# A change to a kernel

A Trainium2 kernel in raw Bass. Each change is traced through the code before it is run; then its result is given, and at the end why.

## The inputs

The reference program's inputs, by name, type and shape:

~~~text
x: float32 [2, 1024, 256]
ctx_1024: float32 [2, 64, 256]
mask_BxS2_bf1: bool [2, 64]
mask_SxS2_bk1: bool [1024, 64]
mask_BxSxS2_ik1: int32 [2, 1024, 64]
g_xattn: float32 [4]
g_ffn: float32 [4]
L0_xattn_Wq: float32 [256, 256]
L0_xattn_bq: float32 [256]
L0_xattn_Wk: float32 [256, 256]
L0_xattn_bk: float32 [256]
L0_xattn_Wv: float32 [256, 256]
L0_xattn_bv: float32 [256]
L0_xattn_Wo: float32 [256, 256]
L0_xattn_bo: float32 [256]
L0_xattn_gamma: float32 [256]
L0_xattn_beta: float32 [256]
L0_ffn_Wr: float32 [256, 8]
L0_ffn_br: float32 [8]
L0_ffn_W1: float32 [8, 256, 1024]
L0_ffn_b1: float32 [8, 1024]
L0_ffn_W2: float32 [8, 1024, 256]
L0_ffn_b2: float32 [8, 256]
L1_xattn_Wq: float32 [256, 256]
L1_xattn_bq: float32 [256]
L1_xattn_Wk: float32 [256, 256]
L1_xattn_bk: float32 [256]
L1_xattn_Wv: float32 [256, 256]
L1_xattn_bv: float32 [256]
L1_xattn_Wo: float32 [256, 256]
L1_xattn_bo: float32 [256]
L1_ffn_Wg: float32 [8, 256, 1024]
L1_ffn_Wu: float32 [8, 256, 1024]
L1_ffn_Wd: float32 [8, 1024, 256]
L2_xattn_Wq: float32 [256, 256]
L2_xattn_Wk: float32 [256, 256]
L2_xattn_Wv: float32 [256, 256]
L2_xattn_wq_h: float32 [256, 16]
L2_xattn_bq_h: float32 [16]
L2_xattn_wk_h: float32 [256, 16]
L2_xattn_bk_h: float32 [16]
L2_xattn_wv_h: float32 [256, 16]
L2_xattn_bv_h: float32 [16]
L2_xattn_Wo: float32 [256, 256]
L2_ffn_router_w: float32 [8, 256]
L2_ffn_w1: float32 [8, 256, 1024]
L2_ffn_b1: float32 [8, 1024]
L2_ffn_w2: float32 [8, 1024, 256]
L2_ffn_b2: float32 [8, 256]
L3_xattn_wq_kernel: float32 [256, 256]
L3_xattn_wq_bias: float32 [256]
L3_xattn_wk_kernel: float32 [256, 256]
L3_xattn_wk_bias: float32 [256]
L3_xattn_wv_kernel: float32 [256, 256]
L3_xattn_wv_bias: float32 [256]
L3_xattn_wo_kernel: float32 [256, 256]
L3_xattn_wo_bias: float32 [256]
L3_ffn_gate_w: float32 [256, 8]
L3_ffn_gate_b: float32 [8]
L3_ffn_w1: float32 [8, 256, 1024]
L3_ffn_b1: float32 [8, 1024]
L3_ffn_w2: float32 [8, 1024, 256]
L3_ffn_b2: float32 [8, 256]
~~~

## The kernel

This version passes the check below. Parts that the changes do not touch are left out, as marked.

~~~python
from contextlib import ExitStack
import numpy as np
import concourse.bass as bass
from concourse import mybir
ALU = mybir.AluOpType
ACT = mybir.ActivationFunctionType
AX = mybir.AxisListType
F32 = mybir.dt.float32
F32R = mybir.dt.float32r
BF16 = mybir.dt.bfloat16
U8 = mybir.dt.uint8
I32 = mybir.dt.int32
U32 = mybir.dt.uint32
P = 128
B, SEQ, D = 2, 1024, 256
S2 = 64
# ... lines 17 to 22 left out
NG = NT // GROUP
H, HD = 16, 16
HC = P // HD
PAIRS = H // 2
STRIPS = 2
SP_ROWS, SP_HEADS, SP_PAIRS = P // STRIPS, HC // STRIPS, HC // STRIPS // 2
VC = 2 * HD + 2
E = 8
F = 1024
FC = F // P
# ... lines 33 to 44 left out
W_OPS = {n: i for i, n in enumerate(("11", "12", "22", "S1", "S3", "S2", "S4"))}
PRODUCTS = {1: ("11", "11"), 2: ("12", "21"), 3: ("S4", "22"), 4: ("22", "T4"), 5: ("S1", "T1"), 6: ("S2", "T2"), 7: ("S3", "T3")}
# ... lines 47 to 49 left out
ITEMS = {0: T // 256 + E - 1, 2: E, 3: E}
# ... lines 51 to 58 left out
def build(nc, a, out, subs):
    with ExitStack() as ctx:
        def sb(name, shape, dt=F32, stack=ctx):
            return stack.enter_context(nc.sbuf_tensor(name, shape, dt))
# ... lines 63 to 75 left out
        gates = sb("gates", [P, 8])
# ... lines 77 to 81 left out
        brow = sb("brow", [P, 3, D])
        bcol = sb("bcol", [P, 4])
        mask8 = sb("mask8", [P, TB, S2], U8)
# ... lines 85 to 125 left out
        with ExitStack() as attn_mem:
            def asb(name, shape, dt=F32):
                return sb(name, shape, dt, attn_mem)
            ctxD = asb("ctxD", [P, KD, B, 2, S2])
            bmask = asb("bmask", [P, NT, S2])
            mask32 = asb("mask32", [P, NT, S2], I32)
            sc = asb("sc", [P, 2, H, S2])
# ... lines 133 to 138 left out
            kblk = sb("kblk", [P, B, KD, HC, S2], stack=mha_mem)
            vblk = sb("vblk", [P, B, PAIRS, VC], stack=mha_mem)
# ... lines 141 to 144 left out
            wh = sb("wh", [P, 3, KD, HD], stack=a2_mem)
            wqkv = sb("wqkv", [P, 3, KD, HD], stack=a2_mem)
            wo8 = sb("wo8", [P, D], stack=a2_mem)
            bh = sb("bh", [HD, 2], stack=a2_mem)
            bvh = sb("bvh", [P, HD], stack=a2_mem)
            khT = sb("khT", [HD, B, S2], stack=a2_mem)
            vh = sb("vh", [P, B, HD + 1], stack=a2_mem)
            qhT = sb("qhT", [HD, T], stack=a2_mem)
            oh8 = sb("oh8", [P, NT, HC, HD], stack=a2_mem)
# ... lines 154 to 192 left out
        in_wat, in_bias, in_mask = sem("in_wat"), sem("in_bias"), sem("in_mask")
# ... lines 194 to 196 left out
        tr_done, xt_done, xl_done = sem("tr_done"), sem("xt_done"), sem("xl_done")
# ... lines 198 to 205 left out
        f_up, f_hi, f_lo, f_used, f_back = (sem(f"f_{n}") for n in ("up", "hi", "lo", "used", "back"))
        p_raw = [sem("p_raw0"), sem("p_raw1")]
        p_wsum, p_whi, p_wup, p_wdown = (sem(f"p_{n}") for n in ("wsum", "whi", "wup", "wdown"))
        p_xsum, p_xhi, p_xlo = (sem(f"p_{n}") for n in ("xsum", "xhi", "xlo"))
# ... lines 210 to 213 left out
        m_ptr, m_pta, m_ptd, m_av, m_rs, m_oh, m_otr, m_ot, m_proj, m_bo = (
            sem(f"m_{n}") for n in ("ptr", "pta", "ptd", "av", "rs", "oh", "otr", "ot", "proj", "bo"))
        m_tab = sem("m_tab")
# ... lines 217 to 249 left out
        bias_at = {0: 96, 1: 160, 3: 224}
        COUNTS = {f"ffn{l}": (4 * ITEMS[l], ITEMS[l], ITEMS[l] * FC, ITEMS[l]) for l in ITEMS}
        PIECES, CHUNKS, EXPERTS = {}, {}, {}
        at = [0, 0, 0, 0]
        for name in subs:
            if name in COUNTS:
                PIECES[name], _, CHUNKS[name], EXPERTS[name] = at
                at = [x + y for x, y in zip(at, COUNTS[name])]
        LOADS, at = {}, [0, 0, 0, 0]
        for name in subs:
            if name in COUNTS:
                LOADS[name] = list(at)
                at = [x + COUNTS[name][1] for x in at]
        MOE = [l for l in (0, 2, 3) if f"ffn{l}" in subs]
        FETCHED, MC, ROW_MOVES, HOT = {}, {}, {}, {}
        for l in MOE:
            before = [b for b in MOE if b < l]
            MC[f"ffn{l}"] = sum(ITEMS[b] * FC for b in before)
# ... lines 268 to 271 left out
        WAT = {layer: i + 1 for i, layer in enumerate(l for l in (0, 1, 2, 3) if f"attn{l}" in subs)}
        MASKS = {layer: i + 1 for i, layer in enumerate(l for l in (1, 2, 3) if f"attn{l}" in subs)}
        N = {name: i for i, name in enumerate(subs)}
        @block.sync
        def _(sp):
# ... lines 277 to 296 left out
            def expert_weights(layer, e, u, pieces=range(4)):
                w1, w2 = a[f"L{layer}_w1"], a[f"L{layer}_w2"]
                for q in pieces:
                    sp.wait_ge(w_lo, PIECES[f"ffn{layer}"] + 4 * u + q + 1)
# ... lines 301 to 305 left out
            def keep_tokens(layer):
                for g in range(NG):
                    sp.wait_ge(ln_done, NT * N[f"ffn{layer}"] + GROUP * (g + 1))
# ... lines 309 to 326 left out
            def load_wat(n):
                if n > 0:
                    before = max(l for l in range(n) if f"attn{l}" in N)
                    sp.wait_ge(x_done, NT * (N[f"attn{before}"] + 1))
                for i in range(4):
                    sp.dma_start(wat[:, i, :, :], a[f"attn{n}"][i].rearrange("(k p) e -> p k e", p=P)).then_inc(in_wat, 16)
# ... lines 333 to 335 left out
            for i, n in enumerate(("bk", "bv", "bo", "gamma", "beta")):
                sp.dma_start(brow0[:, i, :], row(a["L0_xattn_" + n], D)).then_inc(in_bias, 16)
            sp.dma_start(bcol0[:, :], col(a["L0_xattn_bq"])).then_inc(in_bias, 16)
            load_moe()
            def load_vectors(layer):
                if layer == 3 and "attn1" in N:
                    sp.wait_ge(x_done, NT * (N["attn1"] + 1))
                for i, v in enumerate(("bv", "bo")):
                    sp.dma_start(brow[:, i, :], row(a[f"L{layer}_{v}"], D)).then_inc(in_bias, 16)
                for i, v in enumerate(("bq", "bk")):
                    sp.dma_start(bcol[:, KD * i:KD * (i + 1)], a[f"L{layer}_{v}"]).then_inc(in_bias, 16)
                if layer == 1:
                    sp.dma_start(mask8[:, 0:B, :], a["mask_BxS2_bf1"].rearrange("(o b) s -> o b s", o=1).to_broadcast([P, B, S2])).then_inc(in_mask, 16)
            def load_wide_mask():
                sp.dma_start(mask32[:, :, :], a["mask_BxSxS2_ik1"].rearrange("b (t p) s -> p (b t) s", p=P)).then_inc(in_mask, 16)
            def stream_ffn1():
# ... lines 352 to 356 left out
                if "ffn0" in N:
                    sp.wait_ge(w_lo, PRIMED + PIECES["ffn0"] + COUNTS["ffn0"][0])
# ... lines 359 to 367 left out
            def load_attn2(n):
# ... lines 369 to 371 left out
                sp.dma_start(bvh[:, :], row(a["L2_xattn_bv_h"], HD)).then_inc(in_a2, 16)
# ... lines 373 to 390 left out
            for layer in (2, 3):
                if f"ffn{layer}" in N:
                    sp.wait_ge(w_lo, PRIMED + PIECES[f"ffn{layer}"])
# ... lines 394 to 398 left out
                if f"ffn{layer}" in N:
# ... lines 400 to 405 left out
                sp.dma_start(out_dram[:, g * GROUP:(g + 1) * GROUP, :], xs[:, g * GROUP:(g + 1) * GROUP, :]).then_inc(out_done, 16)
            sp.wait_ge(out_done, 16 * NG)
        @block.gpsimd
        def _(pool):
            pool.memset(ident[:, :], 0.0).then_inc(const_done, 1)
            pool.memset(ones[:, :], 1.0).then_inc(const_done, 1)
            pool.memset(eps[:, :], LN_EPS).then_inc(const_done, 1)
            pool.memset(zero[:, :], 0.0).then_inc(const_done, 1)
            pool.memset(hmask[:, :], 0.25).then_inc(const_done, 1)
            pool.memset(tiny[:, :], 1e-6).then_inc(const_done, 1)
            pool.wait_ge(const_done, 6)
            pool.affine_select(out=ident[:, :], in_=ident[:, :], compare_op=ALU.not_equal, fill=1.0,
                               base=0, pattern=[[-1, P]], channel_multiplier=1).then_inc(const_done, 1)
            pool.affine_select(out=hmask[:, :], in_=hmask[:, :], compare_op=ALU.is_ge, fill=0.0,
                               base=0, pattern=[[-HD, HC]], channel_multiplier=1).then_inc(const_done, 1)
            pool.wait_ge(const_done, 8)
            pool.affine_select(out=hmask[:, :], in_=hmask[:, :], compare_op=ALU.is_ge, fill=0.0,
                               base=HD - 1, pattern=[[HD, HC]], channel_multiplier=-1).then_inc(const_done, 1)
            pool.memset(ones_b[:, :], 1.0).then_inc(const_done, 1)
            pool.memset(tri[:, :], 1.0).then_inc(const_done, 1)
            pool.iota(desc[:, :], pattern=[[-1, E]], base=E, channel_multiplier=0, allow_small_or_imprecise_dtypes=True).then_inc(const_done, 1)
            pool.iota(first_row[:, :], pattern=[[SLOTS, E]], base=-1, channel_multiplier=0, allow_small_or_imprecise_dtypes=True).then_inc(const_done, 1)
            pool.iota(steps[:, :], pattern=[[IR[0], E]], base=0, channel_multiplier=0, allow_small_or_imprecise_dtypes=True).then_inc(const_done, 1)
            pool.iota(item_no[:, :], pattern=[[1, NT]], base=0, channel_multiplier=0, allow_small_or_imprecise_dtypes=True).then_inc(const_done, 1)
            pool.iota(lane[:, :], pattern=[[1, P]], base=0, channel_multiplier=0).then_inc(const_done, 1)
            pool.iota(tile_no[:, :], pattern=[[1, MAX_TILES]], base=0, channel_multiplier=0).then_inc(const_done, 1)
            pool.iota(token_code[:, :, :].rearrange("p c t -> p (c t)"), pattern=[[P, 2 * NT]], base=-2 * T, channel_multiplier=0, allow_small_or_imprecise_dtypes=True).then_inc(const_done, 1)
            pool.iota(own_lane[:, :], pattern=[[0, 1]], base=0, channel_multiplier=1, allow_small_or_imprecise_dtypes=True).then_inc(const_done, 1)
            pool.wait_ge(const_done, 19)
            pool.memset(steps[:, 0:1], -1.0).then_inc(const_done, 1)
            pool.affine_select(out=tri[:, :], in_=tri[:, :], compare_op=ALU.is_ge, fill=0.0,
                               base=0, pattern=[[1, P]], channel_multiplier=-1).then_inc(const_done, 1)
            pool.memset(primer[:, 5:6], 0.0).then_inc(y_out, PRIMED)
            for s in range(2):
                pool.dma_start(primer[0:1, 3 + s:4 + s], a["g_ffn"].rearrange("(o n) -> o n", o=1)[:, s:s + 1]).then_inc(y_st[s], 16)
            pool.memset(primer[:, 0:1], 0.0).then_inc(w_lo, PRIMED)
            pool.memset(primer[:, 2:3], 0.0).then_inc(f_used, 1)
            pool.wait_ge(in_bias, bias_at[0])
            pool.wait_ge(gates_done, 1)
            pool.tensor_scalar(nbcol0[:, :], bcol0[:, :], -1.0, None, ALU.mult).then_inc(a0_beta, 1)
            pool.tensor_scalar(brow0[:, 3:5, :], brow0[:, 3:5, :], gates[:, 0:1], None, ALU.mult).then_inc(a0_beta, 1)
            pool.wait_ge(a0_beta, 2)
            for i in range(NT):
# ... lines 449 to 464 stand in the diff
                    pool.tensor_tensor(sc[:, j, :, :], sc[:, j, :, :], smax[:, j, :].unsqueeze(2).to_broadcast([P, H, S2]),
                                       ALU.subtract).then_inc(m_sub, 1)
                def output_bias(i):
                    pool.tensor_tensor(xs[:, i, :], xs[:, i, :], brow[:, 2, :], ALU.add).then_inc(m_bo, 1)
                for j in range(2):
                    subtract(j, j)
                pool.wait_ge(ln_done, NT * (n + 1))
                for j in range(2):
                    output_bias(j)
                for i in range(2, NT, 2):
                    for j in range(2):
                        subtract(i + j, j)
                    for j in range(2):
                        output_bias(i + j)
            def ffn1(n):
                def high(out_, in_, shape):
                    return pool.tensor_tensor(out_, in_, zero[:, :].to_broadcast(shape), ALU.add)
                def unit(u, z, start=False):
                    pool.wait_ge(p_raw[z], 48 if start else 24 * (u - z) + 48)
                    raw, (hi, lo), (d_hi, d_lo) = raw_up[z], pair_up[z], pair_down[z]
                    pool.tensor_tensor(w_sums[:, 0, :, :], raw[:, :, 0, 1, :], raw[:, :, 1, 1, :], ALU.add).then_inc(p_wsum, 1)
                    pool.tensor_tensor(w_sums[:, 1, :, :], raw[:, :, 0, 0, :], raw[:, :, 0, 1, :], ALU.subtract).then_inc(p_wsum, 1)
                    pool.wait_ge(p_wsum, 4 * u + 1)
                    pool.tensor_tensor(w_sums[:, 2, :, :], w_sums[:, 0, :, :], raw[:, :, 0, 0, :], ALU.subtract).then_inc(p_wsum, 1)
                    if not start:
                        pool.wait_ge(p_up, 24 * (u - 1))
                    for k in range(KD):
                        high(hi[:, k, :, :], raw[:, :, k, 0, :], [P, 2, P]).then_inc(p_whi, 1)
                    high(hi[:, 2, :, :], raw[:, :, 1, 1, :], [P, 2, P]).then_inc(p_whi, 1)
                    pool.wait_ge(p_wsum, 4 * u + 3)
                    pool.tensor_tensor(w_sums[:, 3, :, :], raw[:, :, 1, 0, :], w_sums[:, 2, :, :], ALU.subtract).then_inc(p_wsum, 1)
                    for k in range(KD):
                        pool.wait_ge(p_whi, 5 * u + k + 1)
                        pool.tensor_tensor(lo[:, k, :, :], raw[:, :, k, 0, :], hi[:, k, :, :].bitcast(F32), ALU.subtract).then_inc(p_wup, 1)
                    pool.wait_ge(p_whi, 5 * u + 3)
                    pool.tensor_tensor(lo[:, 2, :, :], raw[:, :, 1, 1, :], hi[:, 2, :, :].bitcast(F32), ALU.subtract).then_inc(p_wup, 1)
                    pool.wait_ge(p_wsum, 4 * u + 4)
                    high(hi[:, 3:7, :, :], w_sums[:, :, :, :], [P, 4, 2, P]).then_inc(p_whi, 1)
                    pool.wait_ge(p_whi, 5 * u + 4)
                    pool.tensor_tensor(lo[:, 3:7, :, :], w_sums[:, :, :, :], hi[:, 3:7, :, :].bitcast(F32), ALU.subtract).then_inc(p_wup, 1)
                    if not start:
                        pool.wait_ge(p_down, 4 * (u - 1))
                    high(d_hi, raw_down[z], [P, 2, D]).then_inc(p_whi, 1)
                    pool.wait_ge(p_whi, 5 * u + 5)
                    pool.wait_ge(p_wup, 4 * (u + 1))
# ... lines 510 to 516 stand in the diff
                with pool.Fori(2, UNITS, 2) as u:
                    for z in range(2):
                        unit(u + z, z)
            def moe(layer):
                name = f"ffn{layer}"
                nth, items, tiles, on_pool = MOE.index(layer), ITEMS[layer], IR[layer] // P, not LOW_ON_VECTOR[layer]
                def lower(u, q):
                    pool.wait_ge(w_hi, PIECES[name] + 4 * u + q + 1)
                    pool.tensor_tensor(wlo[:, u % 2, q, :], wraw[:, q, :], whi[:, u % 2, q, :].bitcast(F32), ALU.subtract).then_inc(w_lo, 1)
                def gather(e):
                    if e >= 2:
                        pool.wait_ge(x_tr, EXPERTS[name] + e - 1)
                    for j in range(tiles):
                        pool.indirect_dma_start(out=x_row[:, e % 2, j, :], out_offset=None, in_=x_tok,
                                                in_offset=bass.IndirectOffsetOnAxis(ap=x_idx[:, e * tiles + j:e * tiles + j + 1], axis=0),
                                                bounds_check=T - 1, oob_is_err=False).then_inc(x_in[e % 2], 16)
                def scatter(e):
                    pool.wait_ge(y_copied, EXPERTS[name] + e + 1)
                    for j in range(tiles):
                        pool.indirect_dma_start(out=y_tok[layer],
                                                out_offset=bass.IndirectOffsetOnAxis(ap=y_idx[:, e * tiles + j:e * tiles + j + 1], axis=0),
                                                in_=y_row[:, e % 2, j, :], in_offset=None,
                                                bounds_check=TOPK[layer] * T - 1, oob_is_err=False).then_inc(y_st[e % 2], 16)
                if on_pool:
                    for q in range(4):
                        lower(0, q)
                if layer > 0:
                    pool.wait_ge(zeroed, 1 + 16 * 3)
                pool.wait_ge(ln_kept, 16 * NG * (nth + 1))
                pool.wait_ge(r_idx, nth + 1)
                gather(0)
                gather(1)
                for e in range(items):
                    low = on_pool and e + 1 < items
                    if low:
                        lower(e + 1, 0)
                    if e + 2 < items:
                        gather(e + 2)
                    if low:
                        lower(e + 1, 1)
                        lower(e + 1, 2)
                    if e > 0:
# ... lines 559 to 564 stand in the diff
            if "attn1" in N:
                mha(1, 0, N["attn1"])
            if "ffn1" in N:
                ffn1(N["ffn1"])
            if "attn2" in N:
                pool.wait_ge(x_done, NT * N["attn2"])
                for r in range(2):
                    pool.tensor_copy(ctxD[:, :, :, r, :], ctxT[:, :, :].rearrange("p k (b s) -> p k b s", b=B)).then_inc(a2_pool, 1)
                pool.memset(vh[:, :, HD:HD + 1], 1.0).then_inc(a2_pool, 1)
            if "ffn2" in N:
                moe(2)
            if "attn3" in N:
                mha(3, 1, N["attn3"])
            if "ffn3" in N:
                moe(3)
        @block.tensor
        def _(pe):
            def mm(out_, lhsT, rhs, start, stop):
                return pe.matmul(out_, lhsT, rhs, start=start, stop=stop)
            filler = ident[:, :].bitcast(BF16)
            def fill(bank, count):
                for _ in range(count):
                    pe.matmul(ps[:, bank, 0:2 * P], filler[:, 0:P], filler, start=True, stop=True)
            def turn_norm(n, wide=False, after=None):
                for g in range(NG):
                    pe.wait_ge(ln_done, NT * n + GROUP * (g + 1))
                    if g >= 2 and not wide:
                        pe.wait_ge(xt_done, NG * n + g - 1)
                    for t in range(GROUP):
                        for k in range(KD):
                            last = pe.transpose(ps[:, (g if wide else g % 2) * 2 + k, t * P:(t + 1) * P],
                                                lnx[:, g * GROUP + t, k * P:(k + 1) * P], ident[:, :])
                    last.then_inc(tr_done, 1)
                    if after and g >= 1:
                        after(g - 1)
                if after:
                    after(NG - 1)
            def turn_group(n, g):
                bank = TURN_BANK[n][g]
                pe.wait_ge(ln_done, NT * n + GROUP * (g + 1))
                if g >= 2:
                    pe.wait_ge(xt_done, NG * n + g - 1)
                for t in range(GROUP):
# ... lines 608 to 610 left out
                last.then_inc(tr_done, 1)
# ... lines 612 to 628 left out
            def attn0():
                def turn(g):
# ... lines 631 to 637 left out
                    last.then_inc(tr_done, 1)
# ... lines 639 to 661 left out
                        for c in range(KD):
                            last = mm(o, q_o[:, c, t * P:(t + 1) * P], wat[:, 3, c, :], False, c == KD - 1)
                    last.then_inc(a0_proj, 1)
                turn(0)
                turn(1)
                pe.wait_ge(in_wat, 64)
                query(0)
                pe.wait_ge(ctxT_done, 1)
                for i in (0, 1):
                    for k in range(KD):
                        last = mm(ps[:, 6, i * D:(i + 1) * D], ctxT[:, k, :], wat[:, 1 + i, k, :], k == 0, k == KD - 1)
                last.then_inc(a0_kv, 1)
                turn(2)
                turn(3)
                fill(7, 16)
                pe.wait_ge(a0_k, 2)
                for b in range(B):
                    r = slice(b * S2, (b + 1) * S2)
                    for k in range(KD):
                        mm(ps[:, 7 - b, k * D:(k + 1) * D], k0[r, k * P:(k + 1) * P], v0[r, :], True, True)
                pe.wait_ge(xt_done, NG)
                for b in range(B):
                    r = slice(b * S2, (b + 1) * S2)
                    for k in range(KD):
                        last = mm(ps[:, 4 + b, k:k + 1], k0[r, k * P:(k + 1) * P], ones[r, :], True, True)
                last.then_inc(a0_num, 1)
                query(1)
                pe.wait_ge(in_bias, bias_at[0])
                pe.wait_ge(a0_kvcopy, 2)
                for s in range(NG):
                    numerator(s)
                    if s + 2 < NG:
                        query(s + 2)
                    fill(7, 22)
                    project(s)
                for g in range(NG):
                    if g >= 2:
                        fill(3, 20)
                    turn_group(1, g)
                    if g > 0:
                        logits_group(0, 1, g - 1)
                logits_group(0, 1, NG - 1)
            attn0()
# ... lines 705 to 711 stand in the diff
                for b in range(B):
                    for k in range(KD):
                        last = mm(ps[:, 5, b * D:(b + 1) * D], ctxD[:, k, b, :, :], wat[:, 2, k, :], k == 0, k == KD - 1)
                last.then_inc(m_kv, 1)
                pe.wait_ge(x_done, NT * n - 4)
                fill(0, 30)
                pe.wait_ge(y_copied, EXPERTS[name] + ITEMS[layer - 1])
                turn_group(n, 0)
                pe.wait_ge(m_kblk, 8 * (m + 1))
                pe.wait_ge(m_tab, 5 * (m + 1))
                turn_group(n, 1)
                base = NT * m
                def query(i):
                    for c in range(KD):
                        for k in range(KD):
                            last = mm(ps[:, 0, c * P:(c + 1) * P], wat[:, 0, k, c * P:(c + 1) * P], xT[:, k, bass.ts(i, P)], k == 0, k == KD - 1)
                    last.then_inc(m_q, 1)
                def scores(i, first=False):
                    pe.wait_ge(m_qt, 2 * (base + i + 1))
                    if not first:
                        pe.wait_ge(m_min, base + i)
                    for c in range(KD):
                        for r in range(STRIPS):
                            d = slice(r * SP_ROWS, (r + 1) * SP_ROWS)
                            last = mm(ps[:, 1 + r, c * D:(c + 1) * D], qt[d, 0, c, :],
                                      kblk[d, i // TB, c, r * SP_HEADS:(r + 1) * SP_HEADS, :], True, True)
                            if c == KD - 1:
                                last.then_inc(m_s, 1)
                def turn_probs(i, j):
                    pe.wait_ge(m_exp, base + i + 1)
                    for q in range(PAIRS):
                        last = pe.transpose(ps[:, 3 + q // 4, (q % 4) * P:(q % 4 + 1) * P], sc[:, j, 2 * q:2 * q + 2, :], ident[:, :])
                    last.then_inc(m_ptr, 1)
                def values(i):
                    pe.wait_ge(m_pta, base + i + 1)
                    pe.wait_ge(m_ptd, base + i + 1)
                    for q in range(PAIRS):
                        r, c = q // (KD * SP_PAIRS), q // SP_PAIRS % KD
                        v = c * (PAIRS // KD) + r * SP_PAIRS + q % SP_PAIRS
                        last = mm(ps[:, 5, v * VC:(v + 1) * VC], pt[:, q, :], vblk[:, i // TB, v, :], True, True)
                    last.then_inc(m_av, 1)
                def turn_heads(i):
# ... lines 754 to 797 left out
            def ffn1(n):
# ... lines 799 to 816 left out
                def early(z, tp, fresh_x=False):
                    for i, op in ((2, "21"), (5, "T1")):
                        if fresh_x:
                            pe.wait_ge(p_xlo, 7 * tp + X_OPS[op] + 1)
                        product(0, i, z, tp, True)
                def group(u, z, tp, first=False, fresh_x=False, fresh_next=False, end=False):
                    G = 2 * u + tp
                    before = 1 - z if tp == 0 else z
                    def need_x(op):
                        if fresh_x:
                            pe.wait_ge(p_xlo, 7 * tp + X_OPS[op] + 1)
# ... lines 828 to 923 left out
            def moe(layer, n):
                name = f"ffn{layer}"
# ... lines 926 to 956 left out
                def up(e, s, f, start=False):
                    c = CHUNKS[name] + e * FC + f
# ... lines 959 to 970 left out
                    last.then_inc(f_up, 1)
                def down(e, s, f):
                    c = CHUNKS[name] + e * FC + f
# ... lines 974 to 1021 left out
            if "attn1" in N:
                mha(1, 0, N["attn1"])
            if "ffn1" in N:
                ffn1(N["ffn1"])
            def attn2(n):
# ... lines 1027 to 1031 left out
                for i in range(3):
                    for c in range(KD):
                        for k in range(KD):
                            last = mm(ps[:, 4, (i * KD + c) * HD:(i * KD + c + 1) * HD], wat[:, i, k, c * P:(c + 1) * P],
# ... lines 1036 to 1039 left out
                for k in range(KD):
                    mm(ps[0:HD, 5, 0:P], wqkv[:, 1, k, :], ctxT[:, k, :], k == 0, k == KD - 1)
                for b in range(B):
                    for k in range(KD):
                        last = mm(ps[:, 6, b * HD:(b + 1) * HD], ctxD[:, k, b, :, :], wqkv[:, 2, k, :], k == 0, k == KD - 1)
                last.then_inc(a2_pe, 1)
                pe.wait_ge(xt_done, NG * (n + 1))
                for g in range(NG):
                    for k in range(KD):
                        last = mm(ps[0:HD, g, :], wqkv[:, 0, k, :], xT[:, k, g * GT:(g + 1) * GT], k == 0, k == KD - 1)
# ... lines 1050 to 1052 left out
                for i in range(NT):
                    last = mm(ps[:, 4 + i // TB, (i % TB) * S2:(i % TB + 1) * S2], qhT[:, i * P:(i + 1) * P], khT[:, i // TB, :], True, True)
# ... lines 1055 to 1062 left out
                for q in range(PAIRS):
                    for r in range(2):
                        h = slice(r * S2, (r + 1) * S2)
                        last = mm(ps[:, r, q * (HD + 1):(q + 1) * (HD + 1)], pt[h, q, :], vh[h, 2 * q // TB, :], True, True)
# ... lines 1067 to 1084 left out
            if "attn3" in N:
                mha(3, 1, N["attn3"])
# ... lines 1087 to 1089 left out
        def _(act):
            act.wait_ge(in_gate, 32)
            act.activation(gates[:, :], gates_raw[:, :], ACT.Tanh).then_inc(gates_done, 1)
            act.wait_ge(ctx_tr, 1)
            act.activation(ctxT[:, :, :], ps[:, 7, 0:D].rearrange("p (k s) -> p k s", k=KD), ACT.Copy).then_inc(ctxT_done, 1)
            def copy_turned(n, dst, wide=False):
                for g in range(NG):
                    act.wait_ge(tr_done, NG * n + g + 1)
# ... lines 1098 to 1100 left out
            def copy_group(n, g):
                act.wait_ge(tr_done, NG * n + g + 1)
# ... lines 1103 to 1111 left out
            def attn0():
                def copy(g):
                    act.wait_ge(tr_done, g + 1)
# ... lines 1115 to 1159 left out
            def mha(layer, m, n):
                act.wait_ge(m_kv, m + 1)
                act.wait_ge(in_bias, bias_at[layer])
# ... lines 1163 to 1206 left out
            def ffn1(n):
                act.preload_act_table(ACT.Silu)
                def copy(g):
                    act.wait_ge(tr_done, NG * n + g + 1)
# ... lines 1211 to 1293 left out
            def moe(layer, n):
                name = f"ffn{layer}"
# ... lines 1296 to 1320 left out
                def hidden(e, f, ex, start=False):
                    c = CHUNKS[name] + e * FC + f
                    act.wait_ge(f_up, c + 1)
# ... lines 1324 to 1328 left out
                def expert(e, s, start=False, end=False):
                    ex = act.value_load(item_expert[0:1, bass.ds(e, 1)], min_val=0, max_val=E - 1) if layer == 0 else e
                    for f in range(FC):
                        hidden(e, f, ex, start)
                        if f % 2 == 0 and not end:
                            if f == 4 and not start:
                                act.wait_ge(f_used, CHUNKS[name] + e * FC + 1)
# ... lines 1336 to 1352 left out
            if "attn1" in N:
                mha(1, 0, N["attn1"])
            if "ffn1" in N:
                ffn1(N["ffn1"])
            def attn2(n):
                copy_turned(n, xT)
                act.wait_ge(a2_pe, 1)
                act.activation(wqkv[:, :, :, :], ps[:, 4, 0:3 * KD * HD].rearrange("p (i k j) -> p i k j", i=3, k=KD), ACT.Copy).then_inc(a2_act, 1)
                for g in range(NG):
                    act.wait_ge(a2_pe, 3 + g)
                    act.activation(qhT[:, g * GT:(g + 1) * GT], ps[0:HD, g, :], ACT.Identity, bias=bh[:, 0:1]).then_inc(a2_act, 1)
# ... lines 1364 to 1376 left out
            if "attn3" in N:
                mha(3, 1, N["attn3"])
# ... lines 1379 to 1381 left out
        def _(dve):
# ... lines 1383 to 1393 left out
            def norm_group(n, g):
                dve.wait_ge(std_done, norm_no(n, g) + 1)
                for i in range(g * GROUP, (g + 1) * GROUP):
                    dve.tensor_scalar(lnx[:, i, :], xs[:, i, :], mv[:, i, 0:1], st_rstd[:, i:i + 1],
                                      ALU.subtract, ALU.mult).then_inc(ln_done, 1)
# ... lines 1399 to 1405 left out
            def attn0():
                def first_norm(g):
                    dve.wait_ge(std_done, g + 1)
                    for i in range(g * GROUP, (g + 1) * GROUP):
                        dve.tensor_scalar(lnx[:, i, :], xs[:, i, :], mv[:, i, 0:1], st_rstd[:, i:i + 1],
                                          ALU.subtract, ALU.mult).then_inc(ln_done, 1)
# ... lines 1412 to 1414 left out
                def quotient(s):
                    dve.wait_ge(a0_den, 4 * (s + 1))
                    dve.tensor_tensor(q_den[:, s % 2, :, :], q_den[:, s % 2, :, :], q_inv[:, s % 2, :, :], ALU.mult).then_inc(a0_t, 1)
                    dve.wait_ge(a0_num, s + 2)
                    dve.wait_ge(a0_t, 2 * s + 1)
                    dve.scalar_tensor_tensor(out=q_inv[:, s % 2, :, :], in0=ps[:, 2:4, :], scalar=-1.0, in1=q_inv[:, s % 2, :, :],
                                             op0=ALU.mult, op1=ALU.mult).then_inc(a0_t, 1)
                    dve.wait_ge(a0_t, 2 * s + 2)
                    dve.scalar_tensor_tensor(out=q_o[:, :, :], in0=q_den[:, s % 2, :, :], scalar=2.0, in1=q_inv[:, s % 2, :, :],
                                             op0=ALU.subtract, op1=ALU.mult).then_inc(a0_o, 1)
# ... lines 1425 to 1433 left out
                def second_norm(s):
                    dve.wait_ge(a0_beta, 2)
                    dve.wait_ge(std_done, NG + 2 * s + 1)
                    for i in range(s * GROUP, (s + 1) * GROUP):
                        dve.scalar_tensor_tensor(out=lnx[:, i, :], in0=lnx[:, i, :], scalar=mv[:, i, 0:1], in1=brow0[:, 3, :],
                                                 op0=ALU.subtract, op1=ALU.mult).then_inc(a0_gam, 1)
                    dve.wait_ge(a0_xb, GROUP * (s + 1))
                    for i in range(s * GROUP, (s + 1) * GROUP):
                        dve.wait_ge(a0_gam, i + 1)
                        dve.scalar_tensor_tensor(out=xs[:, i, :], in0=lnx[:, i, :], scalar=st_rstd[:, i:i + 1], in1=xs[:, i, :],
                                                 op0=ALU.mult, op1=ALU.add).then_inc(x_done, 1)
# ... lines 1445 to 1453 left out
                first_norm(NG - 1)
                dve.wait_ge(a0_kv, 1)
                dve.wait_ge(in_bias, bias_at[0])
                link(dve.tensor_tensor(k0[:, :], ps[:, 6, 0:D], brow0[:, 0, :], ALU.add))
                dve.tensor_scalar(k0_min[:, :], k0[:, :], 0.0, None, ALU.min).then_inc(a0_kmin, 1)
                dve.tensor_tensor(v0[:, :], ps[:, 6, D:2 * D], brow0[:, 1, :], ALU.add).then_inc(a0_k, 1)
                dve.wait_ge(a0_kexp, 1)
                dve.scalar_tensor_tensor(out=k0[:, :], in0=k0[:, :], scalar=0.0, in1=k0_min[:, :], op0=ALU.max, op1=ALU.add).then_inc(a0_k, 1)
                features(0)
                dve.wait_ge(a0_num, 1)
                dve.tensor_copy(ksum0[:, :, :], ps[:, 4:6, 0:KD]).then_inc(a0_kvcopy, 1)
                dve.tensor_copy(kv0[:, :, :, :], ps[:, 6:8, :].rearrange("p b (k e) -> p b k e", k=KD)).then_inc(a0_kvcopy, 1)
                for s in range(NG):
                    quotient(s)
                    if s + 1 < NG:
                        features(s + 1)
                    if s > 0:
                        second_norm(s - 1)
                        norm_moments(1, s - 1)
                    if s > 1:
                        norm_group(1, s - 2)
                    residual(s)
                second_norm(NG - 1)
                norm_moments(1, NG - 1)
                norm_group(1, NG - 2)
                norm_group(1, NG - 1)
            attn0()
            def add_rows(layer, n, g):
                dve.wait_ge(fetched[g], 16 * FETCHED[layer])
                for i in range(g * GROUP, (g + 1) * GROUP):
                    ins = dve.scalar_tensor_tensor(out=xs[:, i, :], in0=lnx[:, i, :], scalar=r_w[:, 0, i:i + 1], in1=xs[:, i, :],
                                                   op0=ALU.mult, op1=ALU.add)
                    if TOPK[layer] == 2:
                        link(ins)
                        ins = dve.scalar_tensor_tensor(out=xs[:, i, :], in0=y_second[:, i, :], scalar=r_w[:, 1, i:i + 1], in1=xs[:, i, :],
                                                       op0=ALU.mult, op1=ALU.add)
                    ins.then_inc(x_done, 1)
                    if i > 0:
                        next_stats(n, i - 1)
            def mha(layer, m, n):
                dve.wait_ge(m_kt, KD * (m + 1))
                for b in range(B):
                    for c in range(KD):
# ... lines 1497 to 1503 stand in the diff
                        h = slice(r * S2, (r + 1) * S2)
                        dve.tensor_tensor(vblk[h, b, :, r * HD:(r + 1) * HD],
                                          ps[h, 5, b * D:(b + 1) * D].rearrange("p (q r d) -> p q r d", r=2, d=HD)[:, :, r, :],
                                          brow[h, 0, :].rearrange("p (q r d) -> p q r d", r=2, d=HD)[:, :, r, :],
                                          ALU.add).then_inc(m_kblk, 1)
                dve.wait_ge(in_mask, 16 * MASKS[layer])
                if layer == 1:
                    nb = B
                    src = mask8[:, 0:B, :]
                else:
                    nb = NT
                    src = mask32[:, :, :]
                link(dve.tensor_scalar(bmask[:, 0:nb, :], src, 0.0, BIG, ALU.not_equal, ALU.mult))
                link(dve.tensor_scalar(bmask[:, 0:nb, :], bmask[:, 0:nb, :], MASKED[layer], None, ALU.add))
                base = NT * m
                def bound(i, j):
                    dve.wait_ge(m_s, STRIPS * (base + i + 1))
                    row_ = i // TB if layer == 1 else i
                    dve.tensor_tensor(sc[:, j, :, :], ps[:, 1:3, :].rearrange("p c (h s) -> p (c h) s", h=HC),
                                      bmask[:, bass.ds(row_, 1), :].to_broadcast([P, H, S2]), ALU.min).then_inc(m_min, 1)
                def maxima(i, j):
                    dve.wait_ge(m_min, base + i + 1)
                    dve.tensor_reduce(smax[:, j, :], sc[:, j, :, :], AX.X, ALU.max).then_inc(m_max, 1)
                def probs(i):
                    dve.wait_ge(m_ptr, base + i + 1)
                    dve.tensor_copy(pt[:, 4:8, :], ps[:, 4, :].rearrange("p (q t) -> p q t", q=4)).then_inc(m_ptd, 1)
                def heads(i):
                    av = ps[:, 5, 0:PAIRS * VC].rearrange("p (q v) -> p q v", q=PAIRS)
                    dve.wait_ge(m_av, base + i + 1)
                    dve.reciprocal(rsum[:, :, :], av[:, :, 2 * HD:VC]).then_inc(m_rs, 1)
                    dve.wait_ge(m_rs, base + i + 1)
                    dve.tensor_tensor(oh[:, :].rearrange("p (q r d) -> p q r d", r=2, d=HD),
                                      av[:, :, 0:2 * HD].rearrange("p q (r d) -> p q r d", r=2),
                                      rsum[:, :, :].unsqueeze(3).to_broadcast([P, PAIRS, 2, HD]), ALU.mult).then_inc(m_oh, 1)
                def residual(i):
                    dve.wait_ge(m_proj, base + i + 1)
                    dve.wait_ge(m_bo, (NT + 1) * m + i + 2)
                    dve.scalar_tensor_tensor(out=xs[:, i, :], in0=ps[:, 7, 0:D], scalar=gates[:, layer:layer + 1], in1=xs[:, i, :],
                                             op0=ALU.mult, op1=ALU.add).then_inc(x_done, 1)
                def step(i, j, first=False, ahead=True):
                    probs(i)
                    if ahead:
# ... lines 1546 to 1575 left out
            def ffn1(n):
# ... lines 1577 to 1583 left out
                def x_low(op, tp):
                    dve.wait_ge(p_xhi, 7 * tp + X_OPS[op] + 1)
                    src = x_sums[:, int(op[1]) - 1, :] if op[0] == "T" else x_block(op, tp)
                    dve.tensor_tensor(x_operand(1, op, tp), src, x_operand(0, op, tp).bitcast(F32), ALU.subtract).then_inc(p_xlo, 1)
# ... lines 1588 to 1594 left out
                def product(G, c):
# ... lines 1596 to 1601 left out
                    dve.tensor_tensor(bank, h_act[:, c in ("12", "21"), :], bank, ALU.mult).then_inc(p_h, 1)
# ... lines 1603 to 1662 left out
                dve.wait_ge(p_xlo, 7)
# ... lines 1664 to 1673 left out
                for i in range(NT):
# ... lines 1675 to 1677 left out
                    dve.scalar_tensor_tensor(out=xs[:, i, :], in0=ps[:, BACK[i // 2], i % 2 * D:(i % 2 + 1) * D], scalar=gates[:, 5:6], in1=xs[:, i, :],
                                             op0=ALU.mult, op1=ALU.add).then_inc(x_done, 1)
# ... lines 1680 to 1689 left out
            def choose(mark, scores, top):
                link(dve.scalar_tensor_tensor(out=r_key[:, :, :], in0=scores, scalar=top, in1=per_expert(desc[:, :]), op0=ALU.is_equal, op1=ALU.mult))
                link(dve.tensor_reduce(r_k[:, :], r_key[:, :, :], AX.X, ALU.max))
                return dve.tensor_tensor(mark, r_key[:, :, :], per_token(r_k[:, :]), ALU.is_equal)
            def first_rows_of_items():
# ... lines 1695 to 1702 left out
                link(dve.tensor_tensor(r_grid[:, 0:E, :], r_grid[:, 0:E, :], r_items[:, :].unsqueeze(1).to_broadcast([P, E, E]), ALU.mult))
# ... lines 1704 to 1708 left out
                link(dve.tensor_scalar(r_count[:, :], r_count[:, :], float(IR[0]), -1.0, ALU.mult, ALU.add))
                return r_count[:, :]
            def route(layer, nth, n):
# ... lines 1712 to 1724 left out
                if two:
                    link(choose(r_oh1[:, :, :], r_p[:, :, :], 0.0))
                    link(dve.scalar_tensor_tensor(out=r_pos[:, :, :], in0=r_oh1[:, :, :], scalar=-BIG, in1=r_p[:, :, :], op0=ALU.mult, op1=ALU.add))
# ... lines 1728 to 1740 left out
                if layer:
                    dve.tensor_scalar(r_keep[:, :, :], rank, float(CAP[layer]), FAR, ALU.is_gt, ALU.mult).then_inc(link_s, 1)
# ... lines 1743 to 1746 left out
                for c, mark in enumerate(chosen):
                    link(dve.tensor_tensor(r_key[:, :, :], mark, r_pos[:, :, :], ALU.mult))
# ... lines 1749 to 1760 left out
                dve.tensor_tensor(code[:, :, 0, :], code[:, :, 1, :], per_tile(token_code[:, 2 - TOPK[layer]:2, :]), ALU.mult).then_inc(r_code, 1)
                dve.wait_ge(r_code, 2 * nth + 1)
                dve.tensor_scalar(code[:, :, 1, :], code[:, :, 1, :], own_lane[:, 0:1], None, ALU.mult).then_inc(r_code, 1)
# ... lines 1764 to 1772 left out
            def weigh(layer, nth):
# ... lines 1774 to 1778 left out
                if two:
                    link(dve.tensor_tensor(r_key[:, :, :], r_oh2[:, :, :], r_e[:, :, :], ALU.mult))
                    link(dve.tensor_reduce(r_k[:, :], r_key[:, :, :], AX.X, ALU.add))
                    link(dve.tensor_tensor(r_top[:, 1, :], r_k[:, :], r_top[:, 0, :], ALU.mult))
                    link(dve.tensor_tensor(r_s[:, :], r_top[:, 0, :], r_top[:, 1, :], ALU.add))
                    link(dve.reciprocal(r_s[:, :], r_s[:, :]))
                    link(dve.tensor_tensor(r_top[:, :, :], r_top[:, :, :], r_s[:, :].unsqueeze(1).to_broadcast([P, 2, NT]), ALU.mult))
                link(dve.scalar_tensor_tensor(out=r_w[:, k, :], in0=r_top[:, k, :], scalar=gates[:, 4 + layer:5 + layer],
                                              in1=r_kept[:, k, :], op0=ALU.mult, op1=ALU.mult))
            def moe(layer, n):
                name = f"ffn{layer}"
# ... lines 1790 to 1804 left out
                def lower(e, f):
                    dve.wait_ge(f_hi, CHUNKS[name] + e * FC + f + 1)
                    dve.tensor_tensor(h_lo[:, f % 4, 0:cap], ps[:, f % 2, 0:cap], h_hi[:, f % 4, 0:cap].bitcast(F32), ALU.subtract).then_inc(f_lo, 1)
                def output(e, s):
                    ex = dve.value_load(item_expert[0:1, bass.ds(e, 1)], min_val=0, max_val=E - 1) if layer == 0 else e
                    dve.wait_ge(f_used, CHUNKS[name] + (e + 1) * FC + 1)
# ... lines 1811 to 1851 left out
            if "attn1" in N:
                mha(1, 0, N["attn1"])
            if "ffn1" in N:
                ffn1(N["ffn1"])
            def attn2(n):
# ... lines 1857 to 1861 left out
                link(dve.tensor_scalar(bmask[:, 0:TB, :], mask8[:, :, :], 0.0, BIG, ALU.is_equal, ALU.mult))
# ... lines 1863 to 1867 left out
                dve.tensor_scalar(khT[:, :, :], ps[0:HD, 5, 0:P].rearrange("p (b s) -> p b s", b=B), bh[:, 1:2], 0.25, ALU.add, ALU.mult).then_inc(a2_dve, 1)
                for b in range(B):
                    dve.tensor_tensor(vh[:, b, 0:HD], ps[:, 6, b * HD:(b + 1) * HD], bvh[:, :], ALU.add).then_inc(a2_dve, 1)
# ... lines 1871 to 1878 left out
                dve.tensor_tensor(sc[:, 0, :, :], sc[:, 0, :, :], smax[:, 0, :].unsqueeze(2).to_broadcast([P, H, S2]), ALU.subtract).then_inc(a2_dve, 1)
# ... lines 1880 to 1882 left out
                av = ps[:, 0:2, 0:PAIRS * (HD + 1)].rearrange("p r (q v) -> p r q v", q=PAIRS)
                dve.reciprocal(rs2[:, :, :], av[:, :, :, HD]).then_inc(a2_dve, 1)
                dve.wait_ge(a2_dve, 11)
                for r in range(2):
                    dve.tensor_tensor(oh8[:, :, :, :].rearrange("p (q r) h j -> p q r h j", r=2)[:, :, r, :, :],
                                      av[:, r, :, 0:HD].unsqueeze(2).to_broadcast([P, PAIRS, HC, HD]),
                                      rs2[:, r, :].unsqueeze(2).unsqueeze(3).to_broadcast([P, PAIRS, HC, HD]), ALU.mult).then_inc(a2_dve, 1)
                for i in range(NT):
                    dve.wait_ge(a2_pe, 9 + (2 * i + 3 if i < NT - 1 else 2 * NT))
                    dve.scalar_tensor_tensor(out=xs[:, i, :], in0=ps[:, 4 + i % 2, 0:D], scalar=gates[:, 2:3], in1=xs[:, i, :],
                                             op0=ALU.mult, op1=ALU.add).then_inc(x_done, 1)
# ... lines 1894 to 1903 left out
            if "attn3" in N:
                mha(3, 1, N["attn3"])
# ... lines 1906 to 1912 left out
def kernel(**inputs):
# ... lines 1914 to 1921 left out
    for layer, names in ((1, "L1_xattn_b{}"), (3, "L3_xattn_w{}_bias")):
# ... lines 1923 to 1926 left out
    for layer in (0, 1):
        arrays[f"attn{layer}"] = np.stack([arr(n).T for n in ATTN[layer]])
# ... lines 1929 to 1931 left out
    for layer, (router, w, b) in {0: ("L0_ffn_Wr", "W", "b"), 2: ("L2_ffn_router_w", "w", "b"), 3: ("L3_ffn_gate_w", "w", "b")}.items():
# ... lines 1933 to 1945 left out
~~~

## The check

Each version is built for the chip and then run in the instruction-level simulator with its race detector on. The run must end, and the outputs must be finite and agree with the reference within bounds. A version can fail by a data race, a semaphore race, a deadlock, NaN or inf, wrong values, a read of memory that it has not written, or a refusal by the build. The simulator fills memory that was never written with NaN and refuses most reads of bytes that still belong to an earlier tile. The race detector takes semaphore waits and drains, with what follows from them, as order. Queue order serves between TensorE's matmuls and transposes, except in the row-tile case below; on another engine it does not order a compute instruction's write after an earlier compute instruction's read, whatever the distance. It also counts as data races, when nothing orders them, two engines on one PSUM bank and 32-partition quadrant, reads included; two matmuls from different row tiles of one tiling mode into one bank and quadrant; and two Pool instructions in which different Q7 cores both read or both write the same 16 partitions, the cores being counted from each operand's start partition. A wait on an engine's compute instruction covers its earlier compute instructions. Most reads of SBUF or PSUM bytes last written under another tensor's name are refused, padding included.

## Change 1, to the kernel above

~~~diff
--- before.py
+++ after.py
@@ -449,16 +449,19 @@
                 if i % GROUP == 0:
                     pool.wait_ge(ln_done, i + GROUP)
                 pool.tensor_tensor(xs[:, i, :], xs[:, i, :], brow0[:, 4, :], ALU.add).then_inc(a0_xb, 1)
-            def mha(layer, m, n):
+            def tables(layer, m):
+                name = f"ffn{layer - 1}"
+                pool.memset(vblk[:, :, :, :], 0.0).then_inc(m_tab, 1)
+                pool.wait_ge(m_tab, 5 * m + 1)
+                for r in range(2):
+                    pool.memset(vblk[r * S2:(r + 1) * S2, :, :, 2 * HD + r:2 * HD + r + 1], 1.0).then_inc(m_tab, 1)
+                pool.wait_ge(m_tab, 5 * m + 3)
+                pool.wait_ge(in_bias, bias_at[layer])
+                pool.tensor_scalar(brow[:, 2, :], brow[:, 1, :], gates[:, layer:layer + 1], None, ALU.mult).then_inc(m_bo, 1)
+                pool.wait_ge(f_up, CHUNKS[name] + COUNTS[name][2])
                 for r in range(2):
                     pool.tensor_copy(ctxD[:, :, :, r, :], ctxT[:, :, :].rearrange("p k (b s) -> p k b s", b=B)).then_inc(m_tab, 1)
-                pool.memset(vblk[:, :, :, :], 0.0).then_inc(m_tab, 1)
-                pool.wait_ge(m_tab, 5 * m + 3)
-                for r in range(2):
-                    pool.memset(vblk[r * S2:(r + 1) * S2, :, :, 2 * HD + r:2 * HD + r + 1], 1.0).then_inc(m_tab, 1)
-                pool.wait_ge(m_tab, 5 * m + 5)
-                pool.wait_ge(in_bias, bias_at[layer])
-                pool.tensor_scalar(brow[:, 2, :], brow[:, 1, :], gates[:, layer:layer + 1], None, ALU.mult).then_inc(m_bo, 1)
+            def mha(layer, m, n):
                 pool.wait_ge(m_bo, (NT + 1) * m + 1)
                 def subtract(i, j):
                     pool.wait_ge(m_max, NT * m + i + 1)
@@ -510,7 +513,7 @@
                     pool.tensor_tensor(d_lo, raw_down[z], d_hi.bitcast(F32), ALU.subtract).then_inc(p_wdown, 1)
                     pool.wait_ge(p_wdown, u + 1)
                 unit(0, 0, start=True)
-                pool.wait_ge(tr_done, NG * (n + 1))
+                pool.wait_ge(p_xlo, 9)
                 unit(1, 1, start=True)
                 pool.wait_ge(p_xlo, 14)
                 pool.memset(zero_row, 0.0).then_inc(zeroed, 1)
@@ -559,6 +562,8 @@
                         scatter(e - 1)
                     if low:
                         lower(e + 1, 3)
+                if f"attn{layer + 1}" in N:
+                    tables(layer + 1, layer // 2)
                 scatter(items - 1)
             if "ffn0" in N:
                 moe(0)
@@ -705,7 +710,7 @@
             def mha(layer, m, n):
                 name = f"ffn{layer - 1}"
                 pe.wait_ge(in_wat, 64 * WAT[layer])
-                pe.wait_ge(m_tab, 5 * m + 2)
+                pe.wait_ge(m_tab, 5 * (m + 1))
                 for c in range(KD):
                     for k in range(KD):
                         mm(ps[:, 4, c * P:(c + 1) * P], wat[:, 1, k, c * P:(c + 1) * P], ctxT[:, k, :], k == 0, k == KD - 1)
@@ -1497,7 +1502,7 @@
                         dve.tensor_tensor(kblk[:, b, c, :, :], kt[:, c, b * S2:(b + 1) * S2].unsqueeze(1).to_broadcast([P, HC, S2]),
                                           hmask[:, :].unsqueeze(2).to_broadcast([P, HC, S2]), ALU.mult).then_inc(m_kblk, 1)
                 dve.wait_ge(m_kv, m + 1)
-                dve.wait_ge(m_tab, 5 * m + 3)
+                dve.wait_ge(m_tab, 5 * m + 1)
                 dve.wait_ge(in_bias, bias_at[layer])
                 for b in range(B):
                     for r in range(2):
~~~

### Trace

1. The diff, hunk by hunk.
 - Pool `mha` loses its table block. A new `tables(layer, m)` holds it in another order: vblk zeros (m_tab +1), two vblk one-columns (+2), brow[:, 2] (m_bo +1), then, after a new f_up wait, two ctxD copies (+2).
 - Pool `ffn1`: the wait before `unit(1, 1, start=True)` changes from tr_done NG*(n+1) to p_xlo 9.
 - Pool `moe`: `tables(layer + 1, layer // 2)` is called before the last scatter.
 - PE `mha`: m_tab 5m+2 becomes 5(m+1).
 - DVE `mha`: m_tab 5m+3 becomes 5m+1.

2. Which calls occur. moe(0) calls tables(1, 0) if attn1 is in N, and moe(2) calls tables(3, 1). moe(3) finds no attn4. The mha calls use m = 0 and m = 1, which agrees with layer // 2. The name inside is f"ffn{layer - 1}": ffn0 and ffn2, both in CHUNKS.

3. m_tab values. For m = 0: zeros 1, one-columns 2 and 3, copies 4 and 5. For m = 1: 6, 7 and 8, 9 and 10. Pool waits 5m+1 before the one-columns and 5m+3 after them. No increment of the second round can meet a wait of the first, since Pool reaches tables(3, 1) only after mha(1). Does any consumer use an old number? PE reads ctxD and now waits 5 or 10, which includes both copies. DVE needs the zeros before its vblk writes and waits 1 or 6. Its columns r*HD:(r+1)*HD lie in 0..31, and the one-columns are 32 and 33, so the bytes are disjoint. DVE also waits m_kv, behind PE's m_tab 5(m+1). PE's later `pe.wait_ge(m_tab, 5 * (m + 1))` remains. The counts agree.

4. Q7 cores. The r = 1 memset starts at partition 64, so its core assignment differs from that of the full-height zeroing. The Trainium skill's GPSIMD page says consecutive Pool instructions do not form a barrier between cores. The wait on 5m+1 stands between the overlapping writes, and 5m+3 stands before the following tensor_scalar. The two one-columns use rows 0..63 and 64..127. The copies into ctxD are two full-height writes to different r. This closes.

5. m_bo and brow. In tables(1, 0) the tensor_scalar takes m_bo to 1, then 16 output_bias calls take it to 17; tables(3, 1) makes it 18, and mha waits 17+1. Residual waits (NT+1)*m + i + 2, so 2 for the first tile: unchanged. Could the write of brow[:, 2, :] for layer 3 race with output_bias reads of layer 1? bias_at[3] = 224 needs the layer 3 vectors, whose load waits x_done after attn1. Those DVE residuals waited for the m_bo of output_bias. The read is therefore ordered before the write.

6. Does the earlier in_bias wait deadlock? It now stands before `scatter(items - 1)`. If SP issued the layer's vectors only after something that needs that last scatter, a cycle would form. The printed load_vectors waits only, for layer 3, on x_done of attn1, met long before moe(2). Its call sites are left out, so its place on the SP queue is not visible; no printed line gives a cycle.

7. Does the f_up wait deadlock? The target is CHUNKS + ITEMS*FC. For ffn0, T = 2048, so ITEMS is 8+7 = 15 and the target is 120. Last-item up work needs its weights and rows. With e = 13, `lower(e + 1, 3)` has been issued if Pool lowers, and gather(14) was issued at e = 12. The scatter printed just above the call is scatter(13), at e = 14. Nothing in the printed up path needs scatter(14). This closes.

8. ctxD bytes. It lives in attn_mem, and moe buffers may reuse that space. Before, the copies followed scatter(items-1), hence y_copied of the last item. Now they follow all up products. An engine increment fires on completion, and `last.then_inc(f_up, 1)` sits on the matmul, so anything read only by up work is free. Down weights, hidden values and y_row remain live. y_row cannot lie there on the earlier order either, since its scatter could be in flight at the old copies. What ctxD overlies is in the left-out allocation lines.

9. vblk bytes. The zeros precede the f_up wait and follow only scatter(items-2), that is y_copied of item items-2. Is vblk over something that the last item still reads? vblk is 2*8*34*4 = 2176 bytes per partition and comes after kblk in mha_mem. A weight slot is an awkward match: the last item is 14 (slot 0) in ffn0 and 7 (slot 1) in ffn2. The overlay itself is not printed. The reorder puts the f_up wait exactly before ctxD and not before vblk, consistent with different overlays, but this proves nothing by itself. For attn3, older reads of vblk and ctxD by attn1 and attn2 lie behind x_done, ln and ln_kept, for which moe(2) waits.

10. The ffn1 wait. Old: all four transposes of lnx done. New: nine DVE x_low results, seven of tp 0 and two of tp 1. Does the ninth imply the last transpose? X_OPS is left out. PE's `early` takes "21" and "T1" first; if those are positions 0 and 1, the ninth is T1 of tp 1, a sum over blocks that needs the later group. With another order it could be "21" alone. The chain is PE tr_done, ACT copy, p_xhi, p_xlo, and the ACT order is partly hidden. What unit(1)'s buffers overlie is not printed either.

11. Does p_xlo 9 deadlock? Unit 1 weights serve the second weight unit, while x lows of tp 1 serve the first unit's second group. Pool still waits p_xlo 14 after unit 1. No printed line makes the ninth x_low depend on unit 1. w_sums reuse is covered by p_wup 4*(u+1) at the end of unit 0.

12. Forecast. All visible counts renumber consistently, and legality is unchanged: Pool touches SBUF only. The riskiest new access is the ctxD copy during the last item's down phase, closed by the f_up wait as far as up operands are concerned. The vblk zeroing and the p_xlo 9 substitute rest on unseen overlays; if either is wrong, a data race would be the first failure. The printed lines show none, so a pass is expected.

Verdict before the run: it passes the check (chance of passing: 64 in 100).

### Result

The version passed the check. It also gave the right result on a Trainium2 chip.

## Why change 1 passed

A near version failed with a data race:

~~~text
RaceCondition: Serialization hazard (Pool instruction with Q7 core 4 writing SBUF partitions 64-79 then Pool instruction with Q7 core 0 writing SBUF partitions 64-79): the earlier instruction is Pool instruction #109 and engine Pool is only synchronized with Pool instructions through #108 when the current instruction issues; two Q7 cores both reading, or both writing, the same 16 SBUF partitions at the same time can corrupt data and hang the Pool engine (seen on trn2 hardware). Make the Pool engine wait for the earlier instruction's completion before it issues the current one.
Earlier instruction:
[cut]
~~~

From that version to this one:

~~~diff
--- before.py
+++ after.py
@@ -453,9 +453,10 @@
                 name = f"ffn{layer - 1}"
                 pool.memset(vblk[:, :, :, :], 0.0).then_inc(m_tab, 1)
-                pool.wait_ge(in_bias, bias_at[layer])
-                pool.tensor_scalar(brow[:, 2, :], brow[:, 1, :], gates[:, layer:layer + 1], None, ALU.mult).then_inc(m_bo, 1)
                 pool.wait_ge(m_tab, 5 * m + 1)
                 for r in range(2):
                     pool.memset(vblk[r * S2:(r + 1) * S2, :, :, 2 * HD + r:2 * HD + r + 1], 1.0).then_inc(m_tab, 1)
+                pool.wait_ge(m_tab, 5 * m + 3)
+                pool.wait_ge(in_bias, bias_at[layer])
+                pool.tensor_scalar(brow[:, 2, :], brow[:, 1, :], gates[:, layer:layer + 1], None, ALU.mult).then_inc(m_bo, 1)
                 pool.wait_ge(f_up, CHUNKS[name] + COUNTS[name][2])
                 for r in range(2):
~~~

The place where it could most easily have broken is the Pool order inside `tables`. The checker's rule, stated in the check and in the message, is that two Pool instructions in which different Q7 cores write the same 16 partitions need a wait for the earlier one. The cores are counted from the operand's start partition.

A full-height write puts core 4 on partitions 64-79. The `r = 1` memset of `vblk[r * S2:(r + 1) * S2, ...]` starts at partition 64, so its core 0 writes 64-79.

In the near version the full-height `tensor_scalar` on `brow[:, 2, :]` stood between the zeroing memset and the one-columns. `pool.wait_ge(m_tab, 5 * m + 1)` covers only the zeroing, because the `tensor_scalar` increments `m_bo`, not `m_tab`. Instruction #109 is therefore likely that `tensor_scalar`, and #108 likely the zeroing memset. The two buffers differ; the shared partitions are what counts.

Here the `tensor_scalar` follows the one-columns. `5 * m + 1` orders the zeroing before the `r = 1` memset, and `pool.wait_ge(m_tab, 5 * m + 3)` orders that memset before the `tensor_scalar`. The full-height `ctxD` copies come later and are covered too. Pool compute work issued before the zeroing is covered by `5 * m + 1`, since a wait on an engine's compute instruction covers its earlier compute instructions.

The trace in hindsight. The forecast was right. Step 4 decided it: it saw that the memset at partition 64 changes the core assignment, and closed both sides with the waits `5 * m + 1` and `5 * m + 3`. Step 12 ranked the `ctxD` copy as the riskiest access, while the near version broke at the hazard of step 4.

The recounts hold: `m_tab` 1 to 5 and 6 to 10, `m_bo` 17 then 18, `f_up` 120 for ffn0, 2176 bytes of `vblk`.

Steps 6, 8, 9, 10 and 11 rested partly on left-out lines. The pass shows no deadlock from the early `in_bias` wait or from `p_xlo` 9, and no race that the checker sees from the earlier writes to `vblk`, `ctxD` and unit 1's buffers. The run on a chip gave the right result as well.

To carry over. When Pool instructions are reordered around one whose operand starts at another partition, check that a wait covers the last full-height Pool instruction before it, and that another stands before the next full-height one, even when the buffers differ. A wait on one semaphore does not cover a later instruction that increments another.
